# Causal grouped-query attention block with residual layer norms and LoRA-merged linear layer

A Trainium2 kernel in raw Bass, and a series of changes to it. Each change is traced through the code, then its result is given.

The kernel projects keys, queries and values with operands split into high and low parts, and PE works through the first of these jobs in a first phase over a ring of PSUM banks 3 to 6. In the first phase, score chunks for the row maxima go to banks 0 to 2, where DVE reduces them; DVE for unit 0 and Pool for the later units split the maxima into three bf16 parts, and PE turns them into extra rows of `QS`. A loop of 80 cycles then computes scores, ACT applies Exp into three `PB` slots, and PE accumulates against `VX` in bank 6, while filler jobs for later projections, output projection and feed-forward run in between. Every engine has its own instruction stream, and explicit semaphores such as `job_done`, `max_read`, `probs` and `v_read` are what order them.

## The inputs

The reference program's inputs, by name, type and shape:

~~~text
L0_attn_x: float32 [1, 1024, 512]
L0_attn_Wq: float32 [512, 512]
L0_attn_Wkv: float32 [512, 256]
L0_attn_Wo: float32 [512, 512]
L0_attn_bo: float32 [512]
L0_ffn_lora_A: float32 [8, 16, 512]
L0_ffn_lora_B: float32 [8, 512, 16]
L0_ffn_W: float32 [512, 512]
L0_ffn_bias: float32 [512]
L0_ffn_lora_weights: float32 [8]
~~~

## The kernel

This version passes the check below. Parts that the changes do not touch are left out, as marked.

~~~python
import numpy as np
import concourse.bass as bass
from concourse import mybir
from contextlib import ExitStack
F32 = mybir.dt.float32
F32R = mybir.dt.float32r
BF16 = mybir.dt.bfloat16
ACT = mybir.ActivationFunctionType
ALU = mybir.AluOpType
AX = mybir.AxisListType.X
P = 128
LOWEST = -3.0e38
EPS = 1e-5
ONE_ONE = float(np.array([0x3F803F80], np.uint32).view(np.float32)[0])
ALPHA = 32
def postln_kernel(nc, x, wq, wkv, wo, bo, lora_a, lora_b, w, bias, lora_w, xt, out):
    _, T, D = x.shape
    N_LORA, RANK, _ = lora_a.shape
    HD = 16
    H = D // HD
    G = wkv.shape[2] // HD
    REP = H // G
    NC = D // P
    NT = T // P
    HT = T // 2
    TB = HT // P
    KD = G * HD
    HC = P // HD
    SCALE = 1.0 / HD ** 0.5
    LORA_SCALE = ALPHA / RANK
    assert KD == P and N_LORA * RANK == P and D == HT == 512 and REP == 4 and NC == TB == 4
    NPART = 3
    ROWS = 6 * HD
    NROW = ROWS + NPART
    NU = 2 * G
    CYCLES = [(u, s, p) for u in range(NU) for s in range(2) for p in range(2 * (u // G) + s + 1)]
    FIRST = [CYCLES.index((u, 0, 0)) for u in range(NU)]
    NCYC = len(CYCLES)
    LEAD = 3
    SLOTS = 5
    NP_BUF = 3
    def half_of(u):
        return u // G
    HQ = HT // 2
    def key_blocks(cyc):
        p = CYCLES[cyc][2]
        return 2 * p, 2 * p + 1
    def on_diagonal(cyc):
        u, s, p = CYCLES[cyc]
        return p == 2 * half_of(u) + s
    def pieces(cyc):
        first = [(0, range(0, 2), 0), (0, range(2, 4), 0)]
        return first + ([(1, range(0, 4), P)] if on_diagonal(cyc) else [(1, heads, 0) for _, heads, _ in first])
    def last_of(u, s):
        return CYCLES.index((u, s, 2 * half_of(u) + s))
    LAST_OF = {last_of(u, s): (u, s) for u in range(NU) for s in range(2)}
    def heads_per_bank(width):
        return min(REP, HT // width) if width <= HT // 2 else 1
    def heads_in_banks(width):
        n = heads_per_bank(width)
        return [range(j, j + n) for j in range(0, REP, n)]
    CHUNKS = []
# ... lines 63 to 67 left out
    UNIT_CHUNKS = [sum(1 for ch in CHUNKS if ch[0] < u) for u in range(NU + 1)]
    def chunk_cost(ch):
        _, qb, own, heads = ch
        if not own:
            return 65 + HT
        return len(heads) * (80 + (qb + 1) * P)
    COST = [0]
    for ch in CHUNKS:
        COST.append(COST[-1] + chunk_cost(ch))
    def rows_cycle(u):
        return (FIRST[u] - (LEAD if u > 3 else 2)) if u else -1
    ROWS_AT = {rows_cycle(u): u for u in range(1, NU)}
    SCORE_BANKS = [0]
    for c in range(NCYC):
        SCORE_BANKS.append(SCORE_BANKS[-1] + len(pieces(c)))
    PLAN_A = [(("K", 0, 0), 0), (("Q", 0, 0), 0), (("V", 0, 0), 0), (("Q", 0, 1), 3), (("VT", 0, 0), 4),
              (("Q", 0, 2), 9), (("K", 1, 0), 11), (("V", 1, 0), 14)]
    JOBS = [job for job, _ in PLAN_A]
    NJOB_A = len(JOBS)
    LATER = [("Q", 0, 3), ("Q", 1, 0), ("VT", 1, 0), ("Q", 1, 1), ("WE", 0, 0), ("Q", 1, 2), ("WE", 0, 1),
             ("Q", 1, 3), ("WE", 0, 2), ("WE", 0, 3)]
    JOBS += LATER
    JOB = {job: n for n, job in enumerate(JOBS)}
    RING = 4
    BLOCK_CYCLES = 2 * (2 + 1 + 4)
    BY_ACT = ("V", "VT")
    PROJ = [j for j in JOBS if j[0] in ("K", "Q")]
    PROJ_A = sum(1 for j in JOBS[:NJOB_A] if j in PROJ)
    def chunks_of_job(n, part):
        before, due = PLAN_A[n - 1][1] if n else 0, PLAN_A[n][1]
        a, b = (before + (max(before, due) - before) * p // 3 for p in (part, part + 1))
        return range(a, b)
    def nth(job, kinds):
        return sum(1 for j in JOBS[:JOB[job] + 1] if j[0] in kinds)
    DVE_KINDS = ("K", "Q", "WE")
    HIGH_KINDS = ("K", "Q")
    STEPS = [(kind, b, 0) for b in range(TB) for kind in ("T1a", "T1b", "T2", "WO", "T3", "FF")]
    FILL = dict(zip((2, 5, 6, 8, 10, 11, 13, 14, 16, 17), LATER))
    for n, job in enumerate(STEPS):
        b, k = divmod(n, 6)
        at = ((0, 2, 5, 7, 10, 13) if b < TB - 1 else (0, 1, 3, 6, 9, 11))[k]
        FILL[FIRST[G] + BLOCK_CYCLES * b + at] = job
    assert len(FILL) == len(LATER + STEPS) and max(FILL) < NCYC - 2 and not set(FILL) & set(ROWS_AT)
    assert list(FILL) == sorted(FILL)
    POOL_AT = {c + 1: [("low", PROJ.index(job))] for c, job in FILL.items() if job in PROJ}
    for b in range(TB):
        POOL_AT.setdefault((19, 22, 24, 25)[b], []).append(("x", b))
# ... lines 115 to 120 left out
    WO_AT, LORA_AT, W_AT, SCALE_AT, X_AT = (1, 2), 3, (5, 7), 8, (8, 10, 13, 16)
# ... lines 122 to 124 left out
    WO_HIGH_AT = [15, 18, 21, 23]
    PE_FILL = {"T1a": 520, "T1b": 520, "T2": 520, "T3": 520, "WE": 480, "VT": 300}
    DVE_FILL = {"T1a": 700, "T1b": 700, "T2": 600, "T3": 600, "WE": 700, "Q": 950, "V": 0, "VT": 0, "WO": 1850, "FF": 1850}
    def pe_time(c):
        kind = FILL[c][0] if c in FILL else None
        return HT * len(pieces(c)) * (1 + 1.1) / 2.4 + (PE_FILL.get(kind, 2600) if kind else 0)
    def dve_time(c):
        return DVE_FILL[FILL[c - 1][0]] if c - 1 in FILL else 0
# ... lines 133 to 145 left out
    TURN = FIRST[G] - LEAD
    DUE = [PLAN_A[-1][1]]
# ... lines 148 to 154 left out
    def chunks_of_cycle(c):
        lot = range(DUE[c], DUE[c + 1])
        return [lot[len(lot) * q // 4:len(lot) * (q + 1) // 4] for q in range(4)]
    MAX_BANKS, ST_BANKS = 3, 3
    PV_BANK, MISC = 6, 7
# ... lines 160 to 164 left out
        def take(bank, who):
            behind, user[bank] = user[bank], who
            oldest.remove(bank)
            oldest.append(bank)
            return behind
# ... lines 170 to 175 left out
        def take_chunk(n, bank):
            chunk_bank.append(bank)
            chunk_behind.append(take(bank, n))
# ... lines 179 to 192 left out
    LONG = ("Q", "V", "WO", "FF")
    DIRECT_BANKS = (0, 1, MISC, 2)
    CHUNK_BANK, CHUNK_BEHIND, MISC_BANK, MISC_BEHIND = place_banks()
    B0 = TB
    TAIL = [("T1", 0), ("T1", 1), ("T2", 0), ("T2", 1), ("T1", 2), ("WO", 0), ("T1", 3), ("T2", 2), ("WO", 1),
            ("T2", 3), ("WO", 2), ("T3", 0), ("WO", 3), ("T3", 1), ("FF", 0), ("T3", 2), ("FF", 1), ("T3", 3),
            ("FF", 2), ("FF", 3)]
    TAIL_ACT = [("T2", 0), ("T2", 1), ("T2", 2), ("N1", 0), ("T2", 3), ("N1", 1), ("T3", 0), ("N1", 2), ("T3", 1),
                ("N1", 3), ("T3", 2), ("N2", 0), ("T3", 3), ("N2", 1), ("N2", 2)]
    TAIL_POOL = [("root", 0), ("bias", 0), ("root", 1), ("bias", 1), ("root", 2), ("root", 3), ("root", 0),
                 ("bias", 2), ("root", 1), ("bias", 3), ("root", 2), ("root", 3)]
    ALL_BANKS = MAX_BANKS + ST_BANKS
    WIDE = SCORE_BANKS[rows_cycle(NU - 1) + 1]
    LATE = [(e - WIDE) % ALL_BANKS for e in range(SCORE_BANKS[NCYC - 1], SCORE_BANKS[NCYC])]
    FREE = [bank for bank in range(ALL_BANKS) if bank not in LATE] + [MISC]
    assert len(LATE) == 3 and len(FREE) == 4
    def tail_bank(kind, i, k=0):
        if kind == "T1":
            return FREE[2 * (i % 2) + k]
        return {"T2": LATE[i % 2], "T3": LATE[i % 2], "WO": (PV_BANK, LATE[2])[i % 2], "FF": FREE[i]}[kind]
    ctx = ExitStack()
    with ctx:
        def sb(name, shape, dt=F32):
            return ctx.enter_context(nc.sbuf_tensor(name, shape, dt))
        def sem(name):
            return ctx.enter_context(nc.semaphore(name))
        X = sb("X", [P, NT, D])
        RAW = sb("RAW", [P, NU, HT])
# ... lines 221 to 223 left out
        XT = sb("XT", [P, 2, NC, T], F32R)
        WE = XT[:, 0, :, 0:D]
        WEL = XT[:, 1, :, 0:D]
        CT = XT[:, :, :, D:D + 2 * P].rearrange("p a c (b t) -> p b a c t", b=2)
        X1T = XT[:, :, :, D + 2 * P:D + 4 * P].rearrange("p a c (b t) -> p b a c t", b=2)
        WQ = sb("WQ", [P, 2, NC, D + 2 * KD], F32R)
        QS = sb("QS", [P, SLOTS, REP, HT], BF16)
        KS = sb("KS", [P, G, T], BF16)
        VX = sb("VX", [P, NT, G, 2 * HD])
        PB = sb("PB", [P, NP_BUF, REP, HT])
# ... lines 234 to 238 left out
        Z = sb("Z", [P, HT], BF16)
        scrap = sb("scrap", [P, 2, HT], BF16)
        coef = sb("coef", [P, 1])
        SEL = PB[:, NP_BUF - 1, :, :].rearrange("p j t -> p (j t)")[:, 0:(REP + 1) * NPART * ROWS // 2]
        SELS = SEL.bitcast(BF16).rearrange("p (j a r) -> p j a r", j=REP + 1, a=NPART)
        SEL_Q, SEL_K = SELS[:, 0:REP, :, :], SELS[:, REP, :, :]
        XR = X[:, :, :].rearrange("p b d -> p (b d)").rearrange("p (c t) -> p c t", c=NC)
        MX = sb("MX", [P, 2, TB, REP, 2])
        NM = sb("NM", [P, 2, TB, REP])
        NM2 = sb("NM2", [P, 2, TB, REP])
        NMP = sb("NMP", [P, 2, TB, NPART, REP], BF16)
        NMR = sb("NMR", [P, 2, HT], BF16)
# ... lines 251 to 256 left out
        TC = sb("TC", [P, 9, D])
        CTX = [TC[:, 0, :], TC[:, 1, :]]
        X1 = [TC[:, 2, :], TC[:, 3, :]]
        X1B = [TC[:, 4, :], TC[:, 5, :]]
        OUT = [TC[:, 6, :], TC[:, 7, :]]
# ... lines 262 to 266 left out
        def Y(n):
            return TC[:, 8, :] if n < 2 * TB else RAW[:, n % 4, :]
        norm_order = [(kind, b) for c, (kind, b, _) in FILL.items() if kind in ("WO", "FF")]
        norm_order += [(kind, B0 + i) for kind, i in TAIL if kind in ("WO", "FF")]
        NORM = {job: n for n, job in enumerate(norm_order)}
        PS = ctx.enter_context(nc.psum_tensor("PS", [P, 8, 512], F32))
        scr_q = nc.dram_tensor("scr_q", (2, NC, NPART, P, HT), BF16).ap()
        scr_k = nc.dram_tensor("scr_k", (2, NPART, KD, HT), BF16).ap()
# ... lines 275 to 324 left out
        def score_bank(e):
            return MAX_BANKS + e % ST_BANKS if e < WIDE else (e - WIDE) % (MAX_BANKS + ST_BANKS)
        def job_bank(n):
            return PS[:, 3 + n % RING if n < NJOB_A else MISC_BANK[JOBS[n]], :]
        def freed(job):
            kind, b, _ = job
            if kind == "rows":
                return nm_rows, b + 1
            if kind in ("T1a", "T1b"):
                return ctx_ready, 2 * b + (2 if kind == "T1b" else 1)
            if kind in ("T2", "WO", "T3", "FF"):
                return {"T2": ct_ready, "WO": y1_read, "T3": x1t_ready, "FF": y2_read}[kind], b + 1
            if kind in BY_ACT:
                return v_read, nth(job, BY_ACT)
            return job_freed, nth(job, DVE_KINDS)
        MISC_ORDER = [("rows", 0, 0)] + [FILL[c] if c in FILL else ("rows", ROWS_AT[c], 0)
                                         for c in range(NCYC) if c in FILL or c in ROWS_AT]
        FREED_BY_JOB = set(MISC_ORDER)
        def rows_turned(u):
            return REP + u
        def blocks(bank):
            return bank.rearrange("p (c t) -> p c t", c=NC)
        def x_split(h, c):
            return x_low[h], c + 1
        def wq_part(half, k):
            return WQ[:, half, :, k * P:(k + 1) * P]
        def wq_part_raw(k):
            return wq_raw[:, :, k * P:(k + 1) * P]
# ... lines 353 to 356 left out
        def _(sp):
            def load_turned(h):
                half = slice(h * HT, (h + 1) * HT)
                for c in range(NC):
                    sp.dma_start(XR[:, c, half], xt[c * P:(c + 1) * P, half]).then_inc(x_in[h][c], 16)
# ... lines 362 to 373 left out
            def parts_landed(n):
                sp.wait_ge(parts_out[n % 2], 16 * (n // 2 + 1))
            def load_keys(h, groups, landed):
                parts_landed(PROJ.index(("K", h, 0)))
                src = scr_k[h].rearrange("a (d g) t -> a d g t", g=G)[:, :, groups, :]
                for k, a in enumerate((0, 0, 0, 1, 1, 2)):
                    sp.dma_start(KS[k * HD:(k + 1) * HD, groups, h * HT:(h + 1) * HT], src[a]).then_inc(landed, 16)
            def load_queries(u):
# ... lines 382 to 384 left out
                if u >= SLOTS:
                    sp.wait_ge(scores, SCORE_BANKS[FIRST[u - SLOTS + 1]])
                parts_landed(PROJ.index(("Q", h, c)))
                row = 0
# ... lines 389 to 393 left out
            def move_maxima(u):
                sp.wait_ge(nm_rows, u + 1)
                for a in range(NPART):
                    sp.dma_start(QS[ROWS + a:ROWS + a + 1, u % SLOTS, :, :], NMR[a * REP:(a + 1) * REP, u % 2, :])\
                        .then_inc(nm_in, 16)
            def store(b):
                sp.wait_ge(out_ready, b + 1)
                sp.dma_start(out_v[b], OUT[b % 2]).then_inc(out_done[b % 2], 16)
# ... lines 402 to 445 left out
        def _(pool):
            step = [0]
            def link(ins):
                step[0] += 1
                ins.then_inc(pool_step, 1)
                pool.wait_ge(pool_step, step[0])
            def constant(ins, n):
                ins.then_inc(consts, 1)
                pool.wait_ge(consts, n)
            def low_part(n):
                pool.wait_ge(rest_split, n + 1)
                s = n % 2
                nc.gpsimd.tensor_tensor(parts[:, s, 2, :], rest[:, s, :], parts[:, s, 1, :], ALU.subtract)\
                    .then_inc(parts_ready, 1)
# ... lines 460 to 468 left out
            def wq_low(k):
                pool.wait_ge(wq_high, k + 1)
                nc.gpsimd.tensor_tensor(wq_part(1, k), wq_part_raw(k), wq_part(0, k).bitcast(F32),
                                        ALU.subtract).then_inc(wq_split, 1)
            def x_low_half(h, c):
                half = slice(h * HT, (h + 1) * HT)
                pool.wait_ge(x_high, h * NC + c + 1)
                nc.gpsimd.tensor_tensor(XT[:, 1, c, half], XR[:, c, half], XT[:, 0, c, half].bitcast(F32),
                                        ALU.subtract).then_inc(x_split(h, c)[0], 1)
            heads_of = ident_bf[:, :].rearrange("p (d j) -> p j d", j=HC)[:, 0:REP, :]
            keys_of = ident_bf[:, :].rearrange("p (d g) -> p g d", g=G)[:, 0, :]
            link(nc.gpsimd.memset(SEL, 0.0))
            for a, runs in enumerate(((0, 1, 2), (3, 4), (5,))):
                for k in runs:
                    nc.gpsimd.tensor_copy(SEL_K[:, a, k * HD:(k + 1) * HD], keys_of).then_inc(sel_ready, 1)
            for a, runs in enumerate(((0, 3, 5), (1, 4), (2,))):
                for k in runs:
                    nc.gpsimd.tensor_copy(SEL_Q[:, :, a, k * HD:(k + 1) * HD], heads_of).then_inc(sel_ready, 1)
            pool.wait_ge(sel_ready, 12)
            constant(nc.gpsimd.memset(KS[ROWS:NROW, :, :].rearrange("p g t -> p (g t)").bitcast(F32), ONE_ONE), 5)
            constant(nc.gpsimd.memset(VX[:, :, :, HD:2 * HD], 1.0), 6)
            pool.wait_ge(wv_high, 1)
            nc.gpsimd.tensor_tensor(WQ[:, 1, :, D + KD:D + 2 * KD], wv_raw,
                                    WQ[:, 0, :, D + KD:D + 2 * KD].bitcast(F32), ALU.subtract).then_inc(wv_split, 1)
            wq_low(1)
            wq_low(2)
            wq_low(3)
            for c in range(NC):
# ... lines 497 to 501 left out
            def split_w(c):
                pool.wait_ge(we_high, c + 1)
                nc.gpsimd.tensor_tensor(WEL[:, c, :], w_raw[:, c, :], WE[:, c, :].bitcast(F32), ALU.subtract)\
                    .then_inc(we_split, 1)
            def residual_input(b):
                if b == 0:
                    pool.wait_ge(bo_in, 32)
                    pool.wait_ge(x_back, 16 * NT)
                nc.gpsimd.tensor_tensor(X[:, b, :], X[:, b, :], bo_bc, ALU.add).then_inc(xr_ready, 1)
            def split_wo(c):
                pool.wait_ge(wo_high, c + 1)
                nc.gpsimd.tensor_tensor(WQ[:, 1, c, 0:D], wo_raw[:, c, :], WQ[:, 0, c, 0:D].bitcast(F32),
                                        ALU.subtract).then_inc(wo_split, 1)
            def split_maxima(u):
                par = u % 2
                pool.wait_ge(nm_ready, u + 1)
                if u >= 2:
                    pool.wait_ge(nm_turned, rows_turned(u - 2))
                link(nc.gpsimd.tensor_copy(NMP[:, par, :, 0, :], NM[:, par, :, :]))
                link(nc.gpsimd.tensor_tensor(NM2[:, par, :, :], NM[:, par, :, :], NMP[:, par, :, 0, :],
# ... lines 522 to 526 left out
            def root():
                n = roots[0]
                roots[0] += 1
                pool.wait_ge(ln_var, n + 1)
                s = slice(n % 4, n % 4 + 1)
                if n == 2 * NT - 1:
# ... lines 533 to 536 left out
                link(nc.gpsimd.tensor_tensor(rstd[:, s], mv[:, n % 4, 1:2], minus_half[:, 0:1], ALU.pow))
                nc.gpsimd.tensor_scalar(shift[:, s], mv[:, n % 4, 0:1], rstd[:, s], -1.0, ALU.mult, ALU.mult)                    .then_inc(ln_root, 1)
            def add_bias(b):
                pool.wait_ge(x1_ready, b + 1)
                if b == 0:
                    pool.wait_ge(xr_ready, NT)
                if b >= 2:
                    pool.wait_ge(y2_read, b - 1)
                nc.gpsimd.tensor_tensor(X1B[b % 2], X1[b % 2], bias_bc[:, :], ALU.add).then_inc(x1b_ready, 1)
            for cyc in range(NCYC):
                if cyc in ROWS_AT:
                    split_maxima(ROWS_AT[cyc])
                if on_diagonal(cyc):
                    for k, (_, heads, _) in enumerate(pieces(cyc)):
                        pool.wait_ge(probs, SCORE_BANKS[cyc] + k + 1)
                        blk = PB[:, cyc % NP_BUF, k, :].rearrange("p (j t) -> p j t", j=len(heads))[:, :, 0:P]
                        nc.gpsimd.affine_select(out=blk, in_=blk, compare_op=ALU.is_ge, fill=0.0, base=0,
# ... lines 554 to 565 left out
        def _(act):
            def act_job(n):
                kind, h, c = JOBS[n]
                if kind == "WE":
                    act.wait_ge(*freed(JOBS[n]))
                    nc.scalar.activation(WE[:, c, :], w_raw[:, c, :], ACT.Copy).then_inc(we_high, 1)
                    return
                act.wait_ge(job_done, n + 1)
                if kind == "V":
                    nc.scalar.activation(vT, job_bank(n), ACT.Copy).then_inc(v_read, 1)
                elif kind == "VT":
                    nc.scalar.activation(VX[:, h * TB:(h + 1) * TB, :, 0:HD],
                                         job_bank(n).rearrange("p (b g d) -> p b g d", b=TB, d=HD), ACT.Copy)\
                        .then_inc(v_read, 1)
                else:
                    m = PROJ.index((kind, h, c))
                    if m >= 2:
                        act.wait_ge(parts_out[m % 2], 16 * (m // 2))
                    if m in (2, 3):
                        act.wait_ge(moved, 1 + REP * (m - 2))
                    nc.scalar.activation(parts[:, m % 2, 0, :], job_bank(n), ACT.Copy).then_inc(act_copied, 1)
            def middle_part(n):
                act.wait_ge(*freed(PROJ[n]))
                nc.scalar.activation(parts[:, n % 2, 1, :], rest[:, n % 2, :], ACT.Copy).then_inc(rest_split, 1)
            def turn_rows(u):
                act.wait_ge(nm_turned, rows_turned(u))
                if u >= 3:
                    act.wait_ge(nm_in, 16 * NPART * (u - 2))
                nc.scalar.activation(NMR[0:NPART * REP, u % 2, :], PS[0:NPART * REP, MISC_BANK["rows", u, 0], :],
                                     ACT.Copy)\
                    .then_inc(nm_rows, 1)
            def direct_keys():
                act.wait_ge(moved, 1)
                nc.scalar.activation(KS[0:ROWS, 0, 0:HT], PS[0:ROWS, MISC, :], ACT.Copy).then_inc(moved_act, 1)
            def direct_queries(j):
                act.wait_ge(moved, 2 + j)
                nc.scalar.activation(QS[0:ROWS, 0, j, :], PS[0:ROWS, DIRECT_BANKS[j], :], ACT.Copy).then_inc(moved_act, 1)
            def direct_rows(j, ready):
                act.wait_ge(nm_turned, j + 1)
                nc.scalar.activation(QS[ROWS:NROW, 0, j, :], PS[ROWS:NROW, DIRECT_BANKS[j], :], ACT.Copy)\
                    .then_inc(ready, 1)
            def evacuate(u, s):
# ... lines 608 to 612 left out
                cols = slice(s * HQ, (s + 1) * HQ)
                nc.scalar.activation(RAW[:, u, cols], PS[:, PV_BANK, cols], ACT.Copy).then_inc(raw_out, 1)
            def context_high(b, bank):
                act.wait_ge(t2_done, b + 1)
                if b >= 2:
                    act.wait_ge(wo_done, b - 1)
                nc.scalar.activation(CT[:, b % 2, 0, :, :], blocks(PS[:, bank, :]), ACT.Copy).then_inc(ct_hi, 1)
            def x1_high(b, bank):
                act.wait_ge(t3_done, b + 1)
                if b >= 2:
                    act.wait_ge(ffn_done, b - 1)
                nc.scalar.activation(X1T[:, b % 2, 0, :, :], blocks(PS[:, bank, :]), ACT.Copy).then_inc(x1_hi, 1)
            def scaled(result, n, ready):
                s = slice(n % 4, n % 4 + 1)
                act.wait_ge(ln_root, n + 1)
                nc.scalar.activation(result, Y(n), ACT.Identity, bias=shift[:, s], scale=rstd[:, s])                    .then_inc(ready, 1)
            def first_norm(b):
                if b >= 2:
                    act.wait_ge(x1b_ready, b - 1)
                    act.wait_ge(t3_done, b - 1)
                scaled(X1[b % 2], NORM["WO", b], x1_ready)
            def second_norm(b):
                if b >= 2:
                    act.wait_ge(out_done[b % 2], 16 * (b // 2))
                scaled(OUT[b % 2], NORM["FF", b], out_ready)
            def wq_high_half(k):
                act.wait_ge(wq_rest_in if k else wq_in, 16)
                nc.scalar.activation(wq_part(0, k), wq_part_raw(k), ACT.Copy).then_inc(wq_high, 1)
            def wo_high_half(c):
                act.wait_ge(wo_in, 32)
                act.wait_ge(job_done, JOB[("Q", 1, NC - 1)] + 1)
                nc.scalar.activation(WQ[:, 0, c, 0:D], wo_raw[:, c, :], ACT.Copy).then_inc(wo_high, 1)
            def x_high_half(h, c):
                half = slice(h * HT, (h + 1) * HT)
                act.wait_ge(x_in[h][c], 16)
                nc.scalar.activation(XT[:, 0, c, half], XR[:, c, half], ACT.Copy).then_inc(x_high, 1)
# ... lines 649 to 669 left out
                    act_job(JOB["Q", 0, 1])
                    middle_part(2)
            act_job(JOB["VT", 0, 0])
            act_job(JOB["Q", 0, 2])
            middle_part(3)
            act_job(JOB["K", 1, 0])
            middle_part(4)
            direct_rows(0, first_row)
            direct_rows(2, nm_rows)
            act_job(JOB["V", 1, 0])
            for cyc in range(NCYC):
                if cyc >= NP_BUF:
                    act.wait_ge(pv_done, cyc - NP_BUF + 1)
                if cyc - 2 in LAST_OF:
                    evacuate(*LAST_OF[cyc - 2])
                for k in range(len(pieces(cyc))):
                    e = SCORE_BANKS[cyc] + k
                    act.wait_ge(scores, e + 1)
                    nc.scalar.activation(PB[:, cyc % NP_BUF, k, :], PS[:, score_bank(e), :], ACT.Exp, scale=SCALE)\
# ... lines 689 to 720 left out
        def _(dve):
            step = [0]
            def link(ins):
                step[0] += 1
                ins.then_inc(dve_step, 1)
                dve.wait_ge(dve_step, step[0])
            def chunk_max(n):
# ... lines 728 to 732 left out
                if not own:
                    nc.vector.tensor_reduce(part[:, j0:j1, 0:1], bank, AX, ALU.max).then_inc(max_read, 1)
                    return
                width = (qb + 1) * P
# ... lines 737 to 763 left out
            def dve_job(n):
# ... lines 765 to 771 left out
                else:
                    dve.wait_ge(act_copied, nth(JOBS[n], HIGH_KINDS))
                if kind in ("K", "Q"):
                    m = PROJ.index((kind, h, c))
# ... lines 776 to 778 left out
                    if m < 2:
                        dve.wait_ge(rest_split, m + 1)
                        dve.wait_ge(*freed(JOBS[n]))
                        nc.vector.tensor_tensor(parts[:, s, 2, :], rest[:, s, :], parts[:, s, 1, :], ALU.subtract)\
                            .then_inc(parts_ready, 1)
                else:
                    nc.vector.tensor_tensor(w_raw[:, c, :], bank, w_raw[:, c, :], ALU.add).then_inc(job_freed, 1)
            def normalise_context(b, k, bank):
                n = 2 * b + k
# ... lines 788 to 795 left out
            def context_low(b, bank):
                dve.wait_ge(ct_hi, b + 1)
                nc.vector.tensor_tensor(CT[:, b % 2, 1, :, :], blocks(PS[:, bank, :]),
                                        CT[:, b % 2, 0, :, :].bitcast(F32), ALU.subtract).then_inc(ct_ready, 1)
            def x1_low(b, bank):
                dve.wait_ge(x1_hi, b + 1)
                nc.vector.tensor_tensor(X1T[:, b % 2, 1, :, :], blocks(PS[:, bank, :]),
                                        X1T[:, b % 2, 0, :, :].bitcast(F32), ALU.subtract).then_inc(x1t_ready, 1)
            residuals = [0, 0]
            def y_free(n):
                m = n - 1 if n < 2 * TB else n - 4
                if m >= 0 and (n < 2 * TB or m >= 2 * TB):
                    dve.wait_ge(x1_ready, sum(1 for kind, _ in norm_order[:m + 1] if kind == "WO"))
                    dve.wait_ge(out_ready, sum(1 for kind, _ in norm_order[:m + 1] if kind == "FF"))
            def moments(n):
                s = n % 4
                for read, count in zip((y1_read, y2_read), residuals):
                    if count:
                        dve.wait_ge(read, count)
                link(nc.vector.bn_stats(stats[:, s, :], Y(n)))
                if n < 2 * NT - 1:
                    nc.vector.bn_aggr(mv[:, s, :], stats[:, s, :]).then_inc(ln_var, 1)
                    return
                link(nc.vector.bn_aggr(mv[:, s, :], stats[:, s, :]))
                nc.vector.tensor_scalar_add(mv[:, s, 1:2], mv[:, s, 1:2], EPS).then_inc(ln_var, 1)
                dve.wait_ge(out_done[1], 16 * (NT // 2 - 1))
                dve.wait_ge(out_ready, NT - 1)
# ... lines 823 to 825 left out
            def first_residual(b, bank):
                n = NORM["WO", b]
                y_free(n)
                dve.wait_ge(wo_done, b + 1)
                dve.wait_ge(xr_ready, b + 1)
                nc.vector.tensor_tensor(Y(n), PS[:, bank, :], X[:, b, :], ALU.add).then_inc(y1_read, 1)
                residuals[0] += 1
            def second_residual(b, bank):
# ... lines 834 to 836 left out
                dve.wait_ge(x1b_ready, b + 1)
                nc.vector.tensor_tensor(Y(n), PS[:, bank, :], X1B[b % 2], ALU.add).then_inc(y2_read, 1)
                residuals[1] += 1
            def x_low_half(h, c):
                half = slice(h * HT, (h + 1) * HT)
                dve.wait_ge(x_high, h * NC + c + 1)
                nc.vector.tensor_tensor(XT[:, 1, c, half], XR[:, c, half], XT[:, 0, c, half].bitcast(F32),
                                        ALU.subtract).then_inc(x_split(h, c)[0], 1)
            nc.vector.memset(Z[:, :], 0.0).then_inc(zeros, 1)
            dve.wait_ge(wk_high, 1)
            nc.vector.tensor_tensor(WQ[:, 1, :, D:D + KD], wk_raw, WQ[:, 0, :, D:D + KD].bitcast(F32), ALU.subtract)\
# ... lines 848 to 854 left out
            for n in range(NJOB_A):
                for part in range(3):
                    if part == 2:
                        dve_job(n)
                    for k in chunks_of_job(n, part):
                        chunk_max(k)
                if JOBS[n] == ("V", 0, 0):
                    for j in (1, 3):
                        dve.wait_ge(moved, 2 + j)
                        nc.vector.tensor_copy(QS[0:ROWS, 0, j, :], PS[0:ROWS, DIRECT_BANKS[j], :]).then_inc(moved_dve, 1)
                if JOBS[n] == ("K", 1, 0):
                    for j in (1, 3):
                        dve.wait_ge(nm_turned, j + 1)
                        nc.vector.tensor_copy(QS[ROWS:NROW, 0, j, :], PS[ROWS:NROW, DIRECT_BANKS[j], :])                            .then_inc(odd_rows, 1)
            for cyc in range(NCYC):
                kind, b, _ = job = FILL.get(cyc - 1, ("", 0, 0))
                if kind in ("T1a", "T1b"):
                    normalise_context(b, int(kind == "T1b"), MISC_BANK[job])
                if kind == "WO":
                    first_residual(b, MISC_BANK[job])
                if kind == "FF":
                    second_residual(b, MISC_BANK[job])
                if cyc == SCALE_AT:
                    dve.wait_ge(ab_in, 48)
                    nc.vector.tensor_scalar(bT, bT, coef[:, 0:1], LORA_SCALE, ALU.mult, ALU.mult).then_inc(b_scaled, 1)
                for q, lot in enumerate(chunks_of_cycle(cyc)):
                    for n in lot:
# ... lines 882 to 902 left out
        def _(pe):
            def was_read(user):
                if user in FREED_BY_JOB:
                    pe.wait_ge(*freed(user))
                elif user is not None:
                    pe.wait_ge(max_read, user + 1)
            def chunk_scores(n):
                u, qb, own, heads = CHUNKS[n]
                h, g = divmod(u, G)
                if n == UNIT_CHUNKS[u]:
                    if u == 0:
                        pe.wait_ge(moved_act, 1 + REP // 2)
                        pe.wait_ge(moved_dve, REP // 2)
                    else:
                        pe.wait_ge(qs_in[u % SLOTS], 48 * (u // SLOTS + (u % SLOTS > 0)))
                    if u == 1:
                        pe.wait_ge(ks_in[0], 96)
                    if u == G:
                        pe.wait_ge(ks_in[1], 96)
                width = (qb + 1) * P if own else HT
                k0 = h * HT if own else 0
                was_read(CHUNK_BEHIND[n])
                for k, j in enumerate(heads):
                    last = nc.tensor.matmul(PS[:, CHUNK_BANK[n], k * width:(k + 1) * width],
                                            QS[0:ROWS, u % SLOTS, j, qb * P:(qb + 1) * P],
                                            KS[0:ROWS, g, k0:k0 + width], start=True, stop=True)
                last.then_inc(max_scores, 1)
            def turn_maxima(u):
                was_read(MISC_BEHIND["rows", u, 0])
                pe.wait_ge(nm_parts, u + 1)
                for qb in range(TB):
                    last = nc.tensor.matmul(PS[0:NPART * REP, MISC_BANK["rows", u, 0], qb * P:(qb + 1) * P],
                                            NMP[:, u % 2, qb, :, :].rearrange("p a j -> p (a j)"),
                                            ident_bf[:, :], start=True, stop=True)
                last.then_inc(nm_turned, 1)
            def direct(lhs, slot, bank):
                for a in range(NPART):
                    last = nc.tensor.matmul(PS[0:ROWS, bank, :], lhs[:, a, :], parts[:, slot, a, :],
                                            start=(a == 0), stop=(a == NPART - 1))
                last.then_inc(moved, 1)
            def direct_keys():
                pe.wait_ge(parts_ready, 1)
                pe.wait_ge(sel_ready, 12)
                direct(SEL_K, 0, MISC)
            def direct_queries():
                pe.wait_ge(parts_ready, 2)
                for j in range(REP):
                    if DIRECT_BANKS[j] == MISC:
                        pe.wait_ge(moved_act, 1)
                    direct(SEL_Q[:, j, :, :], 1, DIRECT_BANKS[j])
            def direct_rows():
                pe.wait_ge(nm_parts, 1)
                pe.wait_ge(max_read, UNIT_CHUNKS[1])
                for j in range(REP):
                    for qb in range(TB):
                        last = nc.tensor.matmul(PS[ROWS:NROW, DIRECT_BANKS[j], qb * P:(qb + 1) * P],
                                                NMP[:, 0, qb, :, j], ident_bf[:, :], start=True, stop=True)
                    last.then_inc(nm_turned, 1)
            def rows_moved():
                pe.wait_ge(first_row, 1)
                pe.wait_ge(nm_rows, 1)
                pe.wait_ge(odd_rows, REP // 2)
            def share(part, parts, count):
                return range(count * part // parts, count * (part + 1) // parts)
            def halves(bank, lhs, rhs, part, parts, ready=None):
                terms = [(c, a, b) for c in range(NC) for a, b in ((0, 0), (0, 1), (1, 0))]
                for k in share(part, parts, len(terms)):
                    c, a, b = terms[k]
                    if ready is not None and (a, b) == (0, 0):
                        pe.wait_ge(*ready(c))
                    last = nc.tensor.matmul(bank, lhs(a, c), rhs(b, c), start=(k == 0), stop=(k == len(terms) - 1))
                return last
            def pe_job(n, part, parts=3):
                kind, h, c = JOBS[n]
                bank = job_bank(n)
                half = slice(h * HT, (h + 1) * HT)
                if part == 0:
                    if n >= NJOB_A:
                        was_read(MISC_BEHIND[JOBS[n]])
                    elif n >= RING:
                        pe.wait_ge(*freed(JOBS[n - RING]))
                if kind in ("K", "V", "Q"):
                    if part == 0:
                        pe.wait_ge(*{"K": (wk_split, 1), "V": (wv_split, 1), "Q": (wq_split, c + 1)}[kind])
                        if kind != "K":
                            for cc in range(NC):
                                pe.wait_ge(*x_split(h, cc))
                    col = {"K": D, "V": D + KD, "Q": c * P}[kind]
                    last = halves(bank, lambda a, cc: WQ[:, a, cc, col:col + P],
                                  lambda a, cc: XT[:, a, cc, half], part, parts,
                                  (lambda cc: x_split(h, cc)) if kind == "K" else None)
                elif kind == "VT":
                    if part == 0:
                        pe.wait_ge(*freed(("V", h, 0)))
                    for b in share(part, parts, TB):
                        last = nc.tensor.transpose(bank[:, b * P:(b + 1) * P], vT[:, b * P:(b + 1) * P], ident[:, :])
                elif kind == "WE":
                    if part == parts - 1:
                        pe.wait_ge(b_scaled, 1)
                        last = nc.tensor.matmul(bank, a_raw[:, c * P:(c + 1) * P], bT, start=True, stop=True)
                if part == parts - 1:
                    last.then_inc(job_done, 1)
# ... lines 1005 to 1030 left out
                else:
                    if part == 0:
                        pe.wait_ge(x1t_ready, b + 1)
                        pe.wait_ge(we_split, NC)
                    last = halves(bank, lambda a, c: X1T[:, b % 2, a, c, :],
                                  lambda a, c: (WEL if a else WE)[:, c, :], part, parts)
                    done = ffn_done
                if part == parts - 1:
                    last.then_inc(done, 1)
            def run_idle(count):
                for _ in range(count):
                    nc.tensor.matmul(PS[:, MISC, :], Z[:, 0:P], Z[:, :], start=True, stop=True)
            pe.wait_ge(zeros, 1)
            run_idle(9)
            pe.wait_ge(consts, 1)
            for n in range(NJOB_A):
                for part in range(3):
                    pe_job(n, part)
                    if JOBS[n] == ("V", 1, 0):
                        if part == 0:
                            direct_rows()
                            continue
                        if part == 1:
                            rows_moved()
                            for k in chunks_of_job(n, 0):
                                chunk_scores(k)
                    for k in chunks_of_job(n, part):
                        chunk_scores(k)
                if JOBS[n] == ("Q", 0, 0):
                    direct_keys()
                if JOBS[n] == ("V", 0, 0):
                    direct_queries()
            pe.wait_ge(consts, 6)
            FIRST_BEHIND = {3 + n % RING: JOBS[n] for n in range(NJOB_A - RING, NJOB_A)}
            def filler(cyc, head):
                if cyc not in FILL:
                    return
                kind, b, _ = job = FILL[cyc]
                long = kind in LONG
                if not long and head % 2 == 0:
                    return
                part, parts = (head, REP) if long else (head // 2, 2)
                if job in JOB:
                    pe_job(JOB[job], part, parts)
                else:
                    if part == 0:
                        was_read(MISC_BEHIND[job])
                    pe_step(kind, b, MISC_BANK[job], part, parts)
            def accumulate(cyc):
# ... lines 1080 to 1083 left out
                if cyc == 0:
                    pe.wait_ge(*freed(FIRST_BEHIND[PV_BANK]))
                if p == 0 and u + s:
                    pe.wait_ge(raw_out, 2 * u + s)
# ... lines 1088 to 1095 left out
            def piece_scores(cyc, k):
# ... lines 1097 to 1100 left out
                if e < ST_BANKS:
                    pe.wait_ge(*freed(FIRST_BEHIND[score_bank(e)]))
                elif WIDE <= e < WIDE + MAX_BANKS:
                    pe.wait_ge(max_read, len(CHUNKS))
                elif e >= WIDE + MAX_BANKS + ST_BANKS:
                    pe.wait_ge(probs, e - MAX_BANKS - ST_BANKS + 1)
                elif e >= WIDE:
                    pe.wait_ge(probs, WIDE)
                elif e >= ST_BANKS:
                    pe.wait_ge(probs, e - ST_BANKS + 1)
                nc.tensor.matmul(PS[:, score_bank(e), :], KS[0:NROW, u % G, kb * P:(kb + 1) * P],
                                 QS[0:NROW, u % SLOTS, heads[0]:heads[-1] + 1, s * HQ + skip:(s + 1) * HQ],
                                 start=True, stop=True).then_inc(scores, 1)
            for cyc, (u, _, _) in enumerate(CYCLES):
                if u and cyc == FIRST[u]:
                    pe.wait_ge(nm_in, 16 * NPART * u)
                for j, lot in enumerate(chunks_of_cycle(cyc)):
                    for n in lot:
                        chunk_scores(n)
                    if j < len(pieces(cyc)):
                        piece_scores(cyc, j)
                    filler(cyc, j)
                if cyc:
                    accumulate(cyc - 1)
# ... lines 1125 to 1127 left out
            pe.wait_ge(probs, SCORE_BANKS[NCYC - 1])
            pe.wait_ge(*freed(MISC_ORDER[-1]))
            for n, (kind, i) in enumerate(TAIL):
                if n == 2:
# ... lines 1132 to 1141 left out
                if kind in ("T2", "T3") and i >= 2:
                    pe.wait_ge(*freed((kind, b - 2, 0)))
                if kind == "T3" and i < 2:
                    pe.wait_ge(*freed(("T2", b + 2, 0)))
                if kind == "WO" and i >= 2:
                    pe.wait_ge(*freed((kind, b - 2, 0)))
                if kind == "FF":
                    pe.wait_ge(ctx_ready, 2 * NT)
                for part in range(3):
                    pe_step(kind, b, bank, part)
_INS = ["L0_attn_x", "L0_attn_Wq", "L0_attn_Wkv", "L0_attn_Wo", "L0_attn_bo", "L0_ffn_lora_A", "L0_ffn_lora_B",
        "L0_ffn_W", "L0_ffn_bias", "L0_ffn_lora_weights", "L0_attn_x_turned"]
_OUTS = [((1, 1024, 512), "float32")]
def kernel(**inputs):
# ... lines 1156 to 1171 left out
    for name in _INS:
        a = _np.ascontiguousarray(laid[name])
        arrays[f"in_{name}_dram"] = a
        args.append(nc.dram_tensor(f"in_{name}_dram", a.shape, _mybir.dt.from_np(a.dtype), kind="ExternalInput").ap())
    for i, (shape, dtype) in enumerate(_OUTS):
        dt = _mybir.dt.from_np(_np.dtype(dtype))
        args.append(nc.dram_tensor(f"out_{i}_dram", shape, dt, kind="ExternalOutput").ap())
# ... lines 1179 to 1183 left out
~~~

## The check

Each version is built for the chip and then run in the instruction-level simulator with its race detector on. The run must end, and the outputs must be finite and agree with the reference within bounds. A version can fail by a data race (a PSUM bank conflict among them), a semaphore race, a deadlock, NaN or inf, wrong values, a read of memory that it has not written, or a refusal by the build. The simulator fills memory that was never written with NaN and refuses most reads of bytes that still belong to an earlier tile.

## Change 1, to the kernel above

~~~diff
--- before.py
+++ after.py
@@ -75,17 +75,17 @@
     for ch in CHUNKS:
         COST.append(COST[-1] + chunk_cost(ch))
     def rows_cycle(u):
-        return (FIRST[u] - (LEAD if u > 3 else 2)) if u else -1
+        return (FIRST[u] - (LEAD if u > 1 else 2)) if u else -1
     ROWS_AT = {rows_cycle(u): u for u in range(1, NU)}
     SCORE_BANKS = [0]
     for c in range(NCYC):
         SCORE_BANKS.append(SCORE_BANKS[-1] + len(pieces(c)))
     PLAN_A = [(("K", 0, 0), 0), (("Q", 0, 0), 0), (("V", 0, 0), 0), (("Q", 0, 1), 3), (("VT", 0, 0), 4),
-              (("Q", 0, 2), 9), (("K", 1, 0), 11), (("V", 1, 0), 14)]
+              (("Q", 0, 2), 8), (("K", 1, 0), 11)]
     JOBS = [job for job, _ in PLAN_A]
     NJOB_A = len(JOBS)
-    LATER = [("Q", 0, 3), ("Q", 1, 0), ("VT", 1, 0), ("Q", 1, 1), ("WE", 0, 0), ("Q", 1, 2), ("WE", 0, 1),
-             ("Q", 1, 3), ("WE", 0, 2), ("WE", 0, 3)]
+    LATER = [("Q", 0, 3), ("V", 1, 0), ("Q", 1, 0), ("VT", 1, 0), ("Q", 1, 1), ("WE", 0, 0), ("Q", 1, 2),
+             ("WE", 0, 1), ("Q", 1, 3), ("WE", 0, 2), ("WE", 0, 3)]
     JOBS += LATER
     JOB = {job: n for n, job in enumerate(JOBS)}
     RING = 4
@@ -102,7 +102,7 @@
     DVE_KINDS = ("K", "Q", "WE")
     HIGH_KINDS = ("K", "Q")
     STEPS = [(kind, b, 0) for b in range(TB) for kind in ("T1a", "T1b", "T2", "WO", "T3", "FF")]
-    FILL = dict(zip((2, 5, 6, 8, 10, 11, 13, 14, 16, 17), LATER))
+    FILL = dict(zip((2, 4, 5, 7, 8, 10, 11, 13, 14, 16, 17), LATER))
     for n, job in enumerate(STEPS):
         b, k = divmod(n, 6)
         at = ((0, 2, 5, 7, 10, 13) if b < TB - 1 else (0, 1, 3, 6, 9, 11))[k]
@@ -676,7 +676,6 @@
             middle_part(4)
             direct_rows(0, first_row)
             direct_rows(2, nm_rows)
-            act_job(JOB["V", 1, 0])
             for cyc in range(NCYC):
                 if cyc >= NP_BUF:
                     act.wait_ge(pv_done, cyc - NP_BUF + 1)
@@ -862,10 +861,9 @@
                     for j in (1, 3):
                         dve.wait_ge(moved, 2 + j)
                         nc.vector.tensor_copy(QS[0:ROWS, 0, j, :], PS[0:ROWS, DIRECT_BANKS[j], :]).then_inc(moved_dve, 1)
-                if JOBS[n] == ("K", 1, 0):
-                    for j in (1, 3):
-                        dve.wait_ge(nm_turned, j + 1)
-                        nc.vector.tensor_copy(QS[ROWS:NROW, 0, j, :], PS[ROWS:NROW, DIRECT_BANKS[j], :])                            .then_inc(odd_rows, 1)
+            for j in (1, 3):
+                dve.wait_ge(nm_turned, j + 1)
+                nc.vector.tensor_copy(QS[ROWS:NROW, 0, j, :], PS[ROWS:NROW, DIRECT_BANKS[j], :]).then_inc(odd_rows, 1)
             for cyc in range(NCYC):
                 kind, b, _ = job = FILL.get(cyc - 1, ("", 0, 0))
                 if kind in ("T1a", "T1b"):
@@ -1037,29 +1035,22 @@
                     done = ffn_done
                 if part == parts - 1:
                     last.then_inc(done, 1)
-            def run_idle(count):
+            def run_idle(count, bank=MISC):
                 for _ in range(count):
-                    nc.tensor.matmul(PS[:, MISC, :], Z[:, 0:P], Z[:, :], start=True, stop=True)
+                    nc.tensor.matmul(PS[:, bank, :], Z[:, 0:P], Z[:, :], start=True, stop=True)
             pe.wait_ge(zeros, 1)
             run_idle(9)
             pe.wait_ge(consts, 1)
             for n in range(NJOB_A):
                 for part in range(3):
                     pe_job(n, part)
-                    if JOBS[n] == ("V", 1, 0):
-                        if part == 0:
-                            direct_rows()
-                            continue
-                        if part == 1:
-                            rows_moved()
-                            for k in chunks_of_job(n, 0):
-                                chunk_scores(k)
                     for k in chunks_of_job(n, part):
                         chunk_scores(k)
                 if JOBS[n] == ("Q", 0, 0):
                     direct_keys()
                 if JOBS[n] == ("V", 0, 0):
                     direct_queries()
+            direct_rows()
             pe.wait_ge(consts, 6)
             FIRST_BEHIND = {3 + n % RING: JOBS[n] for n in range(NJOB_A - RING, NJOB_A)}
             def filler(cyc, head):
@@ -1112,7 +1103,13 @@
                                  QS[0:NROW, u % SLOTS, heads[0]:heads[-1] + 1, s * HQ + skip:(s + 1) * HQ],
                                  start=True, stop=True).then_inc(scores, 1)
             for cyc, (u, _, _) in enumerate(CYCLES):
-                if u and cyc == FIRST[u]:
+                if cyc == 0:
+                    pe.wait_ge(*freed(FIRST_BEHIND[PV_BANK]))
+                    run_idle(3, PV_BANK)
+                    pe.wait_ge(first_row, 1)
+                    pe.wait_ge(nm_rows, 1)
+                    pe.wait_ge(odd_rows, REP // 2)
+                elif cyc == FIRST[u]:
                     pe.wait_ge(nm_in, 16 * NPART * u)
                 for j, lot in enumerate(chunks_of_cycle(cyc)):
                     for n in lot:
~~~

The change moves job `("V", 1, 0)` from `PLAN_A` to `LATER`, turns the rows of units 2 and 3 a cycle earlier, issues `direct_rows` after the first-phase loop, and adds idle matmuls into `PV_BANK`. Two things are to be checked: whether `job_done` and `v_read` counts follow the new job order on every engine, and whether each bank `direct_rows` and `run_idle` write has already been read.

`PLAN_A` now holds seven jobs, and `("V", 1, 0)` is `JOBS[8]`, behind `("Q", 0, 3)`. PE issues jobs 0 to 6 in its first loop and the others at ascending `FILL` cycles zipped with `LATER`: V at 4, VT at 7. `job_done` therefore rises in `JOBS` order, and `act_job` waits for `n + 1`, which is 9 for V. `nth` counts `v_read` over the same list: V, VT, V, VT give 1, 2, 3, 4. The half 1 transposes wait for 3, the V copy's own count, so the counts agree.

`direct_rows` writes partitions 96 to 98 of banks 0, 1, 7 and 2. Unit 0 has 1 + 2 + 4 + 4 = 11 chunks, the plan stops at 11, and `max_read` 11 covers them all. In bank 7 the copies read partitions 0 to 95, other quadrants, which the Trainium skill's PSUM page permits. `first_row`, `nm_rows` and `odd_rows` are awaited before the next chunk. `FIRST_BEHIND[PV_BANK]` is `("Q", 0, 1)`; `dve_job` waits for `act_copied` first, so `job_freed` 3 means both readers of bank 6 have finished before `run_idle(3, PV_BANK)`.

Verdict: it passes the check.

Result: the version passed the check.

## Change 2, on top of change 1

~~~diff
--- before.py
+++ after.py
@@ -80,8 +80,8 @@
     SCORE_BANKS = [0]
     for c in range(NCYC):
         SCORE_BANKS.append(SCORE_BANKS[-1] + len(pieces(c)))
-    PLAN_A = [(("K", 0, 0), 0), (("Q", 0, 0), 0), (("V", 0, 0), 0), (("Q", 0, 1), 3), (("VT", 0, 0), 4),
-              (("Q", 0, 2), 8), (("K", 1, 0), 11)]
+    PLAN_A = [(("K", 0, 0), 0), (("Q", 0, 0), 0), (("V", 0, 0), 0), (("Q", 0, 1), 4), (("VT", 0, 0), 5),
+              (("Q", 0, 2), 12), (("K", 1, 0), 16)]
     JOBS = [job for job, _ in PLAN_A]
     NJOB_A = len(JOBS)
     LATER = [("Q", 0, 3), ("V", 1, 0), ("Q", 1, 0), ("VT", 1, 0), ("Q", 1, 1), ("WE", 0, 0), ("Q", 1, 2),
@@ -956,10 +956,6 @@
                         last = nc.tensor.matmul(PS[ROWS:NROW, DIRECT_BANKS[j], qb * P:(qb + 1) * P],
                                                 NMP[:, 0, qb, :, j], ident_bf[:, :], start=True, stop=True)
                     last.then_inc(nm_turned, 1)
-            def rows_moved():
-                pe.wait_ge(first_row, 1)
-                pe.wait_ge(nm_rows, 1)
-                pe.wait_ge(odd_rows, REP // 2)
             def share(part, parts, count):
                 return range(count * part // parts, count * (part + 1) // parts)
             def halves(bank, lhs, rhs, part, parts, ready=None):
~~~

The change raises the chunk counts in `PLAN_A` for the last four first-phase jobs, ending at 16 in place of 11, and deletes the definition of `rows_moved`. Two things are to be checked: whether `direct_rows`, waiting for `max_read` of `UNIT_CHUNKS[1]`, writes only banks whose chunk scores have been read, and whether the unit 1 chunks find their `QS` and `KS` loads issued without a circular wait.

`heads_in_banks` gives the four query blocks of unit 0 1, 2, 4 and 4 chunks, so `UNIT_CHUNKS[1]` is 11. `PLAN_A` now ends at 16, and PE has issued chunks 0 to 15 when it reaches `direct_rows()`. Its `pe.wait_ge(max_read, UNIT_CHUNKS[1])` covers chunks 0 to 10. Chunks 11 to 15 belong to unit 1. `was_read` makes a chunk wait only for the one behind it in its bank, so nothing has waited for the last chunk in each bank; if the three banks are taken in turn, these are chunks 13, 14 and 15. `direct_rows` writes partitions 96 to 98 of banks 0, 1 and 2 among its `DIRECT_BANKS`, unordered with DVE's read of the last chunk there. The Trainium skill's PSUM page makes two engines in one bank and quadrant a collision.

Chunk 11 waits for `qs_in[1]` at 48 and `ks_in[0]` at 96. `load_queries(1)` skips its `scores` wait because 1 is below `SLOTS`, and `load_keys` waits for the first projection's parts. Those waits count no chunk, and jobs 0 and 1, which make the parts, stand ahead of every chunk on PE and DVE, so they close no circle; the bank conflict decides.

Verdict: it fails with a data race.

Result: the version failed with a data race.

~~~text
PsumBankConflict: PSUM bank conflict (core 0): PE WRITE(PS) and the earlier DVE READ(PS) both use PSUM bank 1, partitions 96-127, and nothing orders them: the earlier instruction is DVE instruction #67 and engine PE is only synchronized with DVE instructions through #64. Two engines may not access one 2048-byte PSUM bank within the same 32-partition quadrant at the same time, reads included and whether or not their bytes overlap (here partitions 0-127 on DVE and 96-98 on PE): the bank is one single-ported RAM per partition and the hardware does not arbitrate. On trn2 the NEFF runs to completion and NRT reports TRAINIUM_NC_ERROR_TYPE_PSUM_COLLISION (NRT_EXEC_COMPLETED_WITH_ERR, code 1004), a colliding read can return corrupted data and a colliding Activation or DVE write is mostly dropped; measured for every pairing of a PE write, an Activation read or write and a DVE read or write in one block, clean across quadrants and across banks. Order the two with a semaphore wait, or put them on different banks. (neuron-cc's scheduler fences such pairs, in a pass concourse does not run; Tile serializes the accesses to each PSUM bank.)
[cut]
~~~

## Change 3, on top of change 1

This one passes the check and is taken as given; later changes start from it.

~~~diff
--- before.py
+++ after.py
@@ -477,7 +477,7 @@
                                         ALU.subtract).then_inc(x_split(h, c)[0], 1)
             heads_of = ident_bf[:, :].rearrange("p (d j) -> p j d", j=HC)[:, 0:REP, :]
             keys_of = ident_bf[:, :].rearrange("p (d g) -> p g d", g=G)[:, 0, :]
-            link(nc.gpsimd.memset(SEL, 0.0))
+            link(nc.gpsimd.memset(PB[:, NP_BUF - 1, 0:3, :], 0.0))
             for a, runs in enumerate(((0, 1, 2), (3, 4), (5,))):
                 for k in runs:
                     nc.gpsimd.tensor_copy(SEL_K[:, a, k * HD:(k + 1) * HD], keys_of).then_inc(sel_ready, 1)
@@ -956,10 +956,6 @@
                         last = nc.tensor.matmul(PS[ROWS:NROW, DIRECT_BANKS[j], qb * P:(qb + 1) * P],
                                                 NMP[:, 0, qb, :, j], ident_bf[:, :], start=True, stop=True)
                     last.then_inc(nm_turned, 1)
-            def rows_moved():
-                pe.wait_ge(first_row, 1)
-                pe.wait_ge(nm_rows, 1)
-                pe.wait_ge(odd_rows, REP // 2)
             def share(part, parts, count):
                 return range(count * part // parts, count * (part + 1) // parts)
             def halves(bank, lhs, rhs, part, parts, ready=None):
~~~

## Change 4, on top of change 3

~~~diff
--- before.py
+++ after.py
@@ -477,7 +477,7 @@
                                         ALU.subtract).then_inc(x_split(h, c)[0], 1)
             heads_of = ident_bf[:, :].rearrange("p (d j) -> p j d", j=HC)[:, 0:REP, :]
             keys_of = ident_bf[:, :].rearrange("p (d g) -> p g d", g=G)[:, 0, :]
-            link(nc.gpsimd.memset(PB[:, NP_BUF - 1, 0:3, :], 0.0))
+            link(nc.gpsimd.memset(SEL, 0.0))
             for a, runs in enumerate(((0, 1, 2), (3, 4), (5,))):
                 for k in runs:
                     nc.gpsimd.tensor_copy(SEL_K[:, a, k * HD:(k + 1) * HD], keys_of).then_inc(sel_ready, 1)
@@ -676,6 +676,7 @@
             middle_part(4)
             direct_rows(0, first_row)
             direct_rows(2, nm_rows)
+            act_job(JOB["V", 1, 0])
             for cyc in range(NCYC):
                 if cyc >= NP_BUF:
                     act.wait_ge(pv_done, cyc - NP_BUF + 1)
~~~

The change narrows a memset on the Pool queue back to `SEL` and adds `act_job(JOB["V", 1, 0])` on the scalar engine before its cycle loop. Two things are to be checked: whether the zeroed range covers every element of `SEL_K` and `SEL_Q` that the matmuls read, and whether `job_done` can reach the count that this `act_job` awaits without needing later scalar-engine work.

`SEL` is columns 0 to 719 of the last `PB` slot: (4 + 1) * 3 * 96 bf16 values are 1,440, or 720 words. `SELS` is that range seen as bf16 and holds `SEL_Q` and `SEL_K` whole. `link` makes Pool wait for the memset before the 12 copies, and `direct_keys` waits for `sel_ready` 12, so the selection matmuls read only written elements.

In the version it starts from, `("V", 1, 0)` is `JOBS[8]`, so the added call waits for `job_done` 9. PE's first loop brings it to 7; `FILL` holds `("Q", 0, 3)` at cycle 2 and `("V", 1, 0)` at cycle 4. Cycle 0 has three pieces, e = 0 to 2, one for each of the `ST_BANKS` banks. Cycle 1's first piece is e = 3, which waits for `probs` 1. `probs` counts ACT's Exp passes, and these stand in ACT's cycle loop, behind the added call. ACT waits for PE's cycle 4, and PE, in cycle 1, waits for ACT's first Exp. Pool also stops, at `probs` 1 for cycle 0's diagonal. The circle is closed and the kernel cannot end.

Verdict: it deadlocks.

Result: the version deadlocked.

~~~text
DeadlockException: Deadlock detected!
simulate(): machine quiescent with 47 timeline(s) still parked — deadlock:
  core 0 I-106: parked on SemWait { wait: SyncWait { sync_type: semaphore, id: 159, ant_name: Some("nm_rows"), wait_mode: sem_ge_imm, wait_value: Some(2), wait_reg: None }, receive_overhead_ns: 0 }
  core 0 I-1938: parked on SemWait { wait: SyncWait { sync_type: semaphore, id: 154, ant_name: Some("max_scores"), wait_mode: sem_ge_imm, wait_value: Some(17), wait_reg: None }, receive_overhead_ns: 11 }
  core 0 I-3286: parked on DeviceAcquire { device: Engine { engine: PE, component: WAIT_STAGE }, role: OTHER, parts: DeviceParts { mask: 65535, mode: 0 } }
[cut]
~~~
